# A change to a kernel

A Trainium2 kernel in raw Bass. Each change is traced through the code before it is run; then its result is given, and at the end why.

## The inputs

From the reference program:

~~~python
kernel_name = 'mk_sandwich_d1_jaxref_r4_a9b903'
_drawn_inputs = setup_inputs
def setup_inputs(seed: int=0):
    np.random.seed(seed)
    _w = jnp.asarray
    def _L0_attn_setup():
        import jax, jax.numpy as jnp
        import numpy as np
        N_HEADS = 16
        WINDOW = 64
        GLOBAL_IDX = np.array([0])
        def _global_local_mask(seq_len):
            i = jnp.arange(seq_len)[:, None]
            j = jnp.arange(seq_len)[None, :]
            g = jnp.asarray(GLOBAL_IDX)
            row_global = jnp.isin(jnp.arange(seq_len), g)
            allowed = (jnp.abs(i - j) <= WINDOW) | row_global[:, None] | row_global[None, :]
            return allowed
        key = jax.random.key(seed)
        ks = jax.random.split(key, 9)
        B, S, D = (1, 512, 256)
        w = 0.02
        return {'x': jax.random.normal(ks[0], (B, S, D), jnp.float32), 'Wq': jax.random.normal(ks[1], (D, D), jnp.float32) * w, 'bq': jnp.zeros((D,), jnp.float32), 'Wk': jax.random.normal(ks[2], (D, D), jnp.float32) * w, 'bk': jnp.zeros((D,), jnp.float32), 'Wv': jax.random.normal(ks[3], (D, D), jnp.float32) * w, 'bv': jnp.zeros((D,), jnp.float32), 'Wo': jax.random.normal(ks[4], (D, D), jnp.float32) * w, 'bo': jnp.zeros((D,), jnp.float32)}
    _L0_attn_in = _L0_attn_setup()
    def _L0_ffn_setup():
        import jax, jax.numpy as jnp
        import numpy as np
        B, N, D = (4, 512, 256)
        SPARSITY = 0.01
        key = jax.random.key(seed)
        k1, k2, k3 = jax.random.split(key, 3)
        x = jax.random.normal(k1, (B, N, D), dtype=jnp.float32)
        spatial = jax.random.normal(k2, (D, D), dtype=jnp.float32) * 0.02
        freq = jnp.fft.fft(spatial, axis=-1)
        k = int(D * SPARSITY)
        mag = jnp.abs(freq)
        kth = jax.lax.top_k(mag, k)[0][:, -1:]
        w_sparse = jnp.where(mag >= kth, freq, 0.0 + 0j)
        bias = jax.random.normal(k3, (D,), dtype=jnp.float32) * 0.01
        return {'x': x, 'w_freq_real': jnp.real(w_sparse).astype(jnp.float32), 'w_freq_imag': jnp.imag(w_sparse).astype(jnp.float32), 'bias': bias}
    _L0_ffn_in = _L0_ffn_setup()
    _d = {'L0_attn_x': _L0_attn_in['x'], 'L0_attn_Wq': _L0_attn_in['Wq'], 'L0_attn_bq': _L0_attn_in['bq'], 'L0_attn_Wk': _L0_attn_in['Wk'], 'L0_attn_bk': _L0_attn_in['bk'], 'L0_attn_Wv': _L0_attn_in['Wv'], 'L0_attn_bv': _L0_attn_in['bv'], 'L0_attn_Wo': _L0_attn_in['Wo'], 'L0_attn_bo': _L0_attn_in['bo'], 'L0_ffn_w_freq_real': _L0_ffn_in['w_freq_real'], 'L0_ffn_w_freq_imag': _L0_ffn_in['w_freq_imag'], 'L0_ffn_bias': _L0_ffn_in['bias']}
    _x0 = _d['L0_attn_x']
    _d['L0_attn_x'] = jax.random.normal(jax.random.fold_in(jax.random.key(seed), 1), (1, 4096, 256), dtype=_x0.dtype)
    del _x0
    return _d
def setup_inputs(seed=0):
    import zlib
    import numpy as np
    out = dict(_drawn_inputs(seed))
    spreads = {'L0_attn_bq': (0.0, 0.8),
     'L0_attn_bk': (0.0, 0.8),
     'L0_attn_bv': (0.0, 0.1),
     'L0_attn_bo': (0.0, 0.1)}
    factors = {'L0_attn_Wq': 7.05, 'L0_attn_Wk': 6.71, 'L0_ffn_bias': 7.063}
    for name, (base, spread) in spreads.items():
        noise = np.random.default_rng([zlib.crc32(name.encode()), seed]).standard_normal(out[name].shape)
        drawn = base * np.exp(spread * noise) if base else spread * noise
        out[name] = jnp.asarray(drawn.astype(out[name].dtype))
    for name, factor in factors.items():
        out[name] = (out[name] * factor).astype(out[name].dtype)
    return out
~~~

## The kernel

This version passes the check below. Parts that the changes do not touch are left out, as marked.

~~~python
from contextlib import ExitStack
import numpy as np
import concourse.bass as bass
from concourse import mybir
F32 = mybir.dt.float32
BF16 = mybir.dt.bfloat16
ALU = mybir.AluOpType
ACT = mybir.ActivationFunctionType
AX = mybir.AxisListType
S, D, H = 4096, 256, 16
DH = D // H
DV = DH + 1
WIN = 64
P = 128
EPS = 1e-5
NEG = -1e30
SCALE = DH ** -0.5
DC = D // P
NT = S // P
SP_ = S + 2 * WIN
C1 = 512
N1 = S // C1
B1 = C1 // P
C2 = 256
NF = S // C2
BF = C2 // P
KF = C2 + 2 * WIN
RING = 4
BODY = RING * BF
OUTS = (16 * (C1 // C2), 16)
FRAME_DMAS = 7
LEAD = 4
AW = 3 * WIN
NG = 4
QPARTS = (0, 0, 0, 1, 1, 2)
KPARTS = (0, 1, 2, 0, 1, 0)
R_PROD = 16 * len(QPARTS)
R_PAD = R_PROD
R_MAX = R_PROD + 1
K_MAXPASS = R_PAD + 1
K_PROB = R_MAX + 2
S_PV = 2
S_OV = NG + 1
S_T1 = 6
S_DIV = 7
S_T2 = 8
S_WO = 9
S_ST1 = 10
S_RT1 = 11
S_Z1 = 13
S_X1 = 13
S_ST2 = 14
S_RT2 = 15
S_H2 = 17
S_T3 = 18
S_FF = 19
S_ST3 = 19
S_RT3 = 20
S_Z3 = 25
S_RES = 26
S_OUT = 28
Q0_MAX = 17
Q0_ALL_MAX = 18
Q0_LESS = 19
Q0_EXP = 20
Q0_PV = 34
Q0_OWN = 35
Q0_SUM = 36
Q0_DIV = 37
assert Q0_DIV < NG * BODY + S_T2
def build(nc, x, Wq, bq, Wk, bk, Wv, bv, Wo, bo, w_re, w_im, ff_bias, ident_d, ident_b_d, mask_d, krows_d,
          cos_d, sin_d,
          nsin_d, own_head_d, out):
    q_parts = nc.dram_tensor("q_parts", [NF, 3, D, C2], BF16, kind="Internal").ap()
    k_parts = nc.dram_tensor("k_parts", [3, D, SP_], BF16, kind="Internal").ap()
    ident_b_d, mask_d, krows_d = (table.bitcast(BF16) for table in (ident_b_d, mask_d, krows_d))
    v_rows = nc.dram_tensor("v_rows", [SP_, H * DV], F32, kind="Internal").ap()
    ctx = ExitStack()
    with ctx:
        def sb(name, shape, dt=F32):
            return ctx.enter_context(nc.sbuf_tensor(name, shape, dt))
        def sem(name):
            return ctx.enter_context(nc.semaphore(name))
        ident = sb("ident", [P, P])
        ident_b = sb("ident_b", [P, P], BF16)
        mask_b = sb("mask_b", [P, 4 * WIN], BF16)
        wq, wk, wv, wo = (sb(n, [P, DC, D]) for n in ("wq", "wk", "wv", "wo"))
        mff = sb("mff", [P, DC, D])
        bqk = sb("bqk", [P, 2, DC])
        bv2 = sb("bv2", [P, 2, D])
        bo_all, bf_all = (sb(n, [P, D]) for n in ("bo_all", "bf_all"))
        wre, wim, cosm, sinm, nsin, grT, giT = (
            sb(n, [P, DC, D]) for n in ("wre", "wim", "cosm", "sinm", "nsin", "grT", "giT"))
        q_st = sb("q_st", [P, RING, H, C2], BF16)
        k_st = sb("k_st", [P, RING, H, KF], BF16)
        frame_in = [sem(f"frame_in{i}") for i in range(RING)]
        qk_out = [sem(f"qk_out{i}") for i in range(4)]
        v_out = [sem(f"v_out{i}") for i in range(2)]
        minus_half = sb("minus_half", [P, B1])
        psA = ctx.enter_context(nc.psum_tensor("psA", [P, 2, 512], F32))
        psB = [ctx.enter_context(nc.psum_tensor(f"psB{i}", [P, 512], F32)) for i in range(2)]
        psV = ctx.enter_context(nc.psum_tensor("psV", [P, 512], F32))
        psT = ctx.enter_context(nc.psum_tensor("psT", [P, 512], F32))
        psX = ctx.enter_context(nc.psum_tensor("psX", [P, 512], F32))
        psY = ctx.enter_context(nc.psum_tensor("psY", [P, 512], F32))
        s0 = sb("s0", [P, NT + 1, H])
        e0 = sb("e0", [P, NT + 1, 32])
        ones = sb("ones", [P, P])
        own_head = sb("own_head", [P, H])
        b = dict(locals())
        with ExitStack() as own:
            stage1(nc, own, b)
        with ExitStack() as own:
            stage2(nc, own, b)
def stage1_stored(eng, b):
    for w in range(2):
        eng.wait_ge(b["v_out"][w], 16 * (N1 // 2 + 1))
    for w in range(4):
        eng.wait_ge(b["qk_out"][w], OUTS[w % 2] * (N1 // 2 + 1))
def load_frame(sp, b, f, r):
    q_src = b["q_parts"][bass.ds(f, 1)].rearrange("a t (d h) n -> (a t) d (h n)", h=H)
    k_src = b["k_parts"][:, :, bass.ds(f * C2, KF)].rearrange("t (d h) n -> (t d) h n", h=H)
    for row, count, t in ((0, 3, 0), (3, 2, 1), (5, 1, 2)):
        sp.dma_start(b["q_st"][DH * row:DH * (row + count), r, :, :].rearrange("p h n -> p (h n)"),
                     q_src[t:t + 1].broadcast_to([count, DH, H * C2])).then_inc(b["frame_in"][r], 16)
    for row, count in ((0, 3), (3, 2), (5, 1)):
        sp.dma_start(b["k_st"][DH * row:DH * (row + count), r, :, :], k_src[0:DH * count]).then_inc(b["frame_in"][r], 16)
    sp.dma_start(b["k_st"][R_PAD:R_MAX + 2, r, :, :],
                 b["krows_d"][:, bass.ds(f * C2, KF)].rearrange("r (a n) -> r a n", a=1)
                 .broadcast_to([3, H, KF])).then_inc(b["frame_in"][r], 16)
def stage1(nc, own, b):
    def sb(name, shape, dt=F32):
        return own.enter_context(nc.sbuf_tensor(name, shape, dt))
    part = sb("part", [P, 2, 2, 3, DC, C1], BF16)
    vrow = sb("vrow", [P, 2, B1, H, DV])
    xc = sb("xc", [P, 2, B1, D])
    hc = sb("hc", [P, 2, B1, D])
    hT = sb("hT", [P, 2, DC, C1])
    full = sb("full", [P, 2, DC, C1])
    left = sb("left", [P, 2, 2, DC, C1])
    w_plain = sb("w_plain", [P, 2, DC, D])
    zb = sb("zb", [P, 3 * DC * WIN], BF16)
    zf = sb("zf", [WIN, H * DV])
    st1 = sb("st1", [P, B1, 6])
    mv1 = sb("mv1", [P, B1, 2])
    ve1 = sb("ve1", [P, B1])
    rs1 = sb("rs1", [P, B1])
    CREDIT = {"h_done": 2, "turned": 2, "hT_copied": 1, "part1_done": 2, "left_done": 2,
              "part3_done": 4, "v_done": 4, "v_copied": 2}
    s = {n: own.enter_context(nc.semaphore(n)) for n in (
        "stats_done", "aggr_done", "var_done", "rstd_done", "h_done", "turned", "hT_copied", "qk_done",
        "v_done", "part1_done", "left_done", "part2_done", "part3_done", "v_copied", "ones_set", "zeros_set", "half_set", "bias_set", "ordered", "g_done", "g_copied",
        "ident_in", "re_in", "im_in", "weights_in", "bias_in", "wv_in", "consts_in", "pads_out", "passed")}
    x_in = [own.enter_context(nc.semaphore(f"x_in{i}")) for i in range(2)]
    qk_out, v_out = b["qk_out"], b["v_out"]
    psQK = [[b["psB"][0], b["psB"][1]], [b["psX"], b["psY"]]]
    psG = [[b["psV"], b["psT"]], [b["psX"], b["psY"]]]
    psVV = [b["psV"], b["psT"]]
    block = own.enter_context(nc.Block())
    PAIRS = N1 // 2
    def after(eng, name, n):
        eng.wait_ge(s[name], n + CREDIT.get(name, 0))
    def apart(eng):
        eng.sem_inc(s["passed"], 1)
    def chunks(eng, body):
        with eng.Fori(0, PAIRS - 1) as i:
            for par in range(2):
                body(i * 2 + par, par, i, False)
        for par in range(2):
            body(N1 - 2 + par, par, PAIRS - 1, True)
    @block.sync
    def _(sp):
        for w in range(4):
            sp.sem_inc(qk_out[w], OUTS[w % 2])
        for w in range(2):
            sp.sem_inc(v_out[w], 16)
        for name, n in CREDIT.items():
            sp.sem_inc(s[name], n)
        def load(c, par):
            after(sp, "h_done", c - 1)
            sp.dma_start(xc[:, par, :, :],
                         b["x"][0, bass.ds(c * C1, C1), :].rearrange("(j p) d -> p j d", p=P)).then_inc(x_in[par], 16)
        def body(c, par, use, last):
            if not last:
                load(c + 2, par)
            elif par == 0:
                for f in (0, 1):
                    load_frame(sp, b, f, f)
            after(sp, "part3_done", c * 2 + 1)
            for i in range(C1 // C2):
                sp.dma_start(b["q_parts"][bass.ds(c * (C1 // C2) + i, 1)].rearrange("a t (o p) n -> p (a t o) n", p=P),
                             part[:, par, 0, :, :, i * C2:(i + 1) * C2].rearrange("p t o n -> p (t o) n"))\
                    .then_inc(qk_out[2 * par], 16)
            after(sp, "part3_done", c * 2 + 2)
            sp.dma_start(b["k_parts"][:, :, bass.ds(c * C1 + WIN, C1)].rearrange("t (o p) n -> p (t o) n", p=P),
                         part[:, par, 1, :, :, :].rearrange("p t o n -> p (t o) n")).then_inc(qk_out[2 * par + 1], 16)
            after(sp, "v_copied", c * 2 + 2)
            sp.dma_start(b["v_rows"][bass.ds(c * C1 + WIN, C1), :].rearrange("(j p) n -> p j n", p=P),
                         vrow[:, par, :, :, :].rearrange("p j h d -> p j (h d)")).then_inc(v_out[par], 16)
        def fetch(dst, src, signal):
            sp.dma_start(dst, src).then_inc(s[signal], 16)
        rows = "(c p) n -> p c n"
        for name, src in (("wre", "w_re"), ("cosm", "cos_d"), ("nsin", "nsin_d"), ("wim", "w_im"), ("sinm", "sin_d")):
            fetch(b[name][:, :, :], b[src].rearrange(rows, p=P), "im_in" if name in ("wim", "sinm") else "re_in")
            if name == "cosm":
                load(0, 0)
        fetch(b["ident"][:, :], b["ident_d"], "ident_in")
        for i, name in enumerate(("bq", "bk")):
            for c in range(DC):
                sp.dma_start(b["bqk"][:, i, c:c + 1], b[name].rearrange("(h d) -> d h", d=DH)[c * DH // DC:(c + 1) * DH // DC],
                             allow_slow_non_contiguous=True).then_inc(s["bias_in"], 16)
        for i, src in enumerate(("Wq", "Wk")):
            fetch(w_plain[:, i, :, :], b[src].rearrange(rows, p=P), "weights_in")
        fetch(b["wv"][:, :, :], b["Wv"].rearrange(rows, p=P), "wv_in")
        fetch(b["bv2"][:, :, :], b["bv"].rearrange("(a c n) -> a c n", a=1, c=1).broadcast_to([P, 2, D]), "wv_in")
        load(1, 1)
        fetch(b["wo"][:, :, :], b["Wo"].rearrange(rows, p=P), "consts_in")
        for dst, src in (("bo_all", "bo"), ("bf_all", "ff_bias")):
            fetch(b[dst][:, :], b[src].rearrange("(a n) -> a n", a=1).broadcast_to([P, D]), "consts_in")
        fetch(b["ident_b"][:, :], b["ident_b_d"], "consts_in")
        fetch(b["own_head"][:, :], b["own_head_d"], "consts_in")
        for i in range(2):
            fetch(b["mask_b"][:, i * 2 * WIN:(i + 1) * 2 * WIN], b["mask_d"], "consts_in")
        fetch(b["q_st"][R_PAD:R_PAD + 1, :, :, :].rearrange("p r h n -> p (r h) n"),
              b["krows_d"][1:2, 0:C2].rearrange("r (a n) -> r a n", a=1).broadcast_to([1, RING * H, C2]), "consts_in")
        sp.wait_ge(s["zeros_set"], 2)
        for at in (0, WIN + S):
            fetch(b["k_parts"][:, :, at:at + WIN].rearrange("t (c p) n -> p (t c) n", p=P),
                  zb[:, :].rearrange("p (t n) -> p t n", n=WIN), "pads_out")
            fetch(b["v_rows"][at:at + WIN, :], zf[:, :], "pads_out")
        sp.wait_ge(s["pads_out"], 16 * 4)
        chunks(sp, body)
        sp.wait_ge(s["consts_in"], 16 * 8)
    @block.vector
    def _(dve):
        def norm(c, par, use):
            dve.wait_ge(x_in[par], use * 16 + 16)
            for j in range(B1):
                nc.vector.bn_stats(st1[:, j, :], xc[:, par, j, :]).then_inc(s["stats_done"], 1)
            for j in range(B1):
                after(dve, "stats_done", c * B1 + j + 1)
                apart(dve)
                nc.vector.bn_aggr(mv1[:, j, :], st1[:, j, :]).then_inc(s["aggr_done"], 1)
            after(dve, "aggr_done", c * B1 + B1)
            nc.vector.tensor_scalar(ve1[:, :], mv1[:, :, 1], EPS, None, ALU.add).then_inc(s["var_done"], 1)
            after(dve, "rstd_done", c + 1)
            after(dve, "turned", c - 1)
            for j in range(B1):
# ... lines 249 to 281 left out
        def rstd(c):
            after(pool, "var_done", c + 1)
            nc.gpsimd.tensor_tensor(rs1[:, :], ve1[:, :], b["minus_half"][:, :], ALU.pow).then_inc(s["rstd_done"], 1)
        def body(c, par, use, last):
            if not (last and par == 1):
                rstd(c + 1)
            for w in range(2):
                after(pool, "part2_done", c * 2 + w + 1)
                nc.gpsimd.tensor_tensor(part[:, par, w, 2], left[:, par, w], part[:, par, w, 1], ALU.subtract)\
                    .then_inc(s["part3_done"], 1)
# ... lines 292 to 301 left out
        def hT_copy(c, par):
            after(act, "turned", c + 1)
            after(act, "v_done", c * 2 - 2)
            nc.scalar.copy(hT[:, par, :, :], b["psA"][:, :, :]).then_inc(s["hT_copied"], 1)
        def body(c, par, use, last):
            for w in range(2):
                act.wait_ge(s["qk_done"], c * 2 + w + 1)
                after(act, "left_done", c * 2 + w - 1)
                act.wait_ge(qk_out[2 * par + w], OUTS[w] * use + OUTS[w])
                for o in range(DC):
                    for dst in (full[:, w, o, :], part[:, par, w, 0, o, :]):
                        op = nc.scalar.activation(dst, psQK[w][o][:, :], ACT.Identity, bias=b["bqk"][:, w, o:o + 1],
                                                  scale=(SCALE, 1.0)[w])
                op.then_inc(s["part1_done"], 1)
            if not (last and par == 1):
                hT_copy(c + 1, 1 - par)
# ... lines 318 to 328 left out
        def turn(c, par):
            after(pe, "h_done", c + 1)
            after(pe, "hT_copied", c)
            for j in range(B1):
                for d in range(DC):
                    op = nc.tensor.transpose(b["psA"][:, d, j * P:(j + 1) * P], hc[:, par, j, d * P:(d + 1) * P],
                                             b["ident"][:, :])
            op.then_inc(s["turned"], 1)
# ... lines 337 to 371 left out
def stage2(nc, own, b):
    def sb(name, shape, dt=F32):
        return own.enter_context(nc.sbuf_tensor(name, shape, dt))
    q_st, k_st, frame_in = b["q_st"], b["k_st"], b["frame_in"]
    prob = sb("prob", [P, NG, 4, 2, P])
    x1 = sb("x1", [P, 4, D])
    att = sb("att", [P, 2, D])
# ... lines 379 to 382 left out
    res = sb("res", [P, 2, D])
    oslot = sb("oslot", [P, NG, P])
    v_st = sb("v_st", [P, RING, BF + 1, H, DV])
    k0 = sb("k0", [P, H], BF16)
# ... lines 387 to 411 left out
    TILES = (NT + 1) // 3
    v_all = [k_st[:, r, :, :].rearrange("p h n -> p (h n)").bitcast(F32)[:, 0:TILES * H * DV] for r in range(3)]
    CREDIT = {"a_read": 2, "exp_done": 2, "pv_done": 4, "ov_done": 1, "t1_done": 1, "osum_done": 2,
              "e2_done": 1, "e3_done": 3, "wo_done": 1, "ff_done": 1, "att_read": 1, "ff_read": 3,
              "eg_done": 2, "gp_done": 8, ("z_done", 0): 2, ("z_done", 1): 2, ("z_done", 2): 2}
    s = {n: own.enter_context(nc.semaphore(n)) for n in (
# ... lines 418 to 452 left out
    for n in ("stat_done", "aggr_done", "var_done", "rstd_done", "z_done"):
        for which in range(3):
            s[n, which] = own.enter_context(nc.semaphore(f"{n}{which}"))
    v_in = [own.enter_context(nc.semaphore(f"v_in{i}")) for i in range(RING)]
    x_in = [own.enter_context(nc.semaphore(f"xblock_in{i}")) for i in range(4)]
    shift_in = [own.enter_context(nc.semaphore(f"shift_in{i}")) for i in range(2)]
    out_st = [own.enter_context(nc.semaphore(f"out_st{i}")) for i in range(2)]
    v0_in = own.enter_context(nc.semaphore("v0_in"))
    block = own.enter_context(nc.Block())
    BODIES = NT // BODY
    SLOTS = NG * BODY
    def after(eng, name, n):
        eng.wait_ge(s[name], n + CREDIT.get(name, 0))
    def apart(eng):
        eng.sem_inc(s["passed"], 1)
    def bodies(eng, step):
        for slot in range(SLOTS):
            step(slot, 0, True, False)
        with eng.Fori(1, BODIES - 1) as i:
            for slot in range(SLOTS):
                step(slot, i, False, False)
        for slot in range(SLOTS + S_OUT + 1):
            step(slot, BODIES - 1, False, True)
    def main(slot):
        return divmod(slot, NG) if slot < SLOTS else None
    def at(slot, offset, first, last):
        k, rest = divmod(slot - offset, NG)
        return k if rest == 0 and k < BODY + (last and offset >= S_T2) and (k >= 0 or not first) else None
    def before(k, mine, other, last):
        n = (NG * k + mine - other) // NG + 1
        return min(n, BODY + 1) if last else n
    def ahead(k, last):
        return not last or k + LEAD < BODY
    def late(slot, last):
        return last and slot >= NG * (BODY - LEAD)
    def residuals(eng, compute, slot, i, first, last):
        base = i * BODY
# ... lines 490 to 505 left out
    def _(sp):
# ... lines 507 to 511 left out
        def load_v(f, r):
            sp.dma_start(v_st[:, r, :, :, :].rearrange("p t h d -> p t (h d)"),
                         b["v_rows"][bass.ds(f * C2, (BF + 1) * P), :].rearrange("(t p) n -> p t n", p=P))\
                .then_inc(v_in[r], 16)
        def load_x(n, k):
            sp.dma_start(xin[:, k % 4, :], b["x"][0, bass.ds(n * P, P), :]).then_inc(x_in[k % 4], 16)
        def place_shifts(i, kf):
            after(sp, "shT_done", i * RING + kf + 1)
            for part in range(2):
                sp.dma_start(q_st[R_MAX + part:R_MAX + part + 1, kf % RING, :, :],
                             shiftT[part * H:part * H + H, kf % 2, :]).then_inc(shift_in[kf % 2], 16)
        def step(slot, i, first, last):
            base = i * BODY
            if main(slot):
                k, g = main(slot)
                if k % 2 == 0 and g == 2:
                    if ahead(k, last) or k == LEAD:
                        place_shifts(i, (k + LEAD) // BF - 1)
            k = at(slot, S_OV + 1, first, last)
            if k is not None and k % BF == BF - 1 and (not last or k < 0):
                after(sp, "b_done", 8 * (base + k) + 8)
# ... lines 533 to 565 left out
    def _(pe):
# ... lines 567 to 592 left out
        def query0(r, j):
            for h in range(H):
                op = nc.tensor.matmul(b["psA"][:, 0, 2 * AW + H + h:2 * AW + H + h + 1],
                                      k_st[0:R_PROD, r, h, j * P:j * P + P], q0[0:R_PROD, h:h + 1],
                                      start=True, stop=True)
            return op
        def turn_shifts(i, km):
            kf = km // BF - 1
            after(pe, "shift_step", 6 * (i * RING + kf) + 4)
            for j in range(BF):
                op = nc.tensor.transpose(
                    b["psA"][0:2 * H, 1, 2 * AW + j * WIN:2 * AW + (j + 1) * WIN].bitcast(BF16),
                    hilo[:, kf % 2, j, :, :].rearrange("p a h -> p (a h)"), b["ident_b"][:, :])
            return op
        def scores(n, k, u):
            r, j = k // BF % RING, k % BF
            after(pe, "exp_done", 8 * n + u - 1)
            for hh in range(2):
                for t in range(2):
                    c = (hh * 2 + t) * P
                    op = nc.tensor.matmul(b["psB"][u % 2][:, c:c + P],
                                          k_st[0:K_PROB, r, 2 * u + hh, (j + t) * P:(j + t + 1) * P],
                                          q_st[0:K_PROB, r, 2 * u + hh, j * P:j * P + P], start=True, stop=True)
            op.then_inc(s["b_done"], 1)
        def values(n, k, g):
            r, j = k // BF % RING, k % BF
            after(pe, "sel_done", 8 * n + 2 * g + 2)
            if g == 0:
                after(pe, "ov_done", n)
            for t in range(2):
                for hq in range(4):
                    op = nc.tensor.matmul(b["psV"][32 * hq:32 * hq + DV, g * P:g * P + P], v_st[:, r, j + t, 4 * g + hq, :],
                                          prob[:, g, hq, t, :], start=(t == 0), stop=(t == 1), skip_group_check=True)
            op.then_inc(s["pv_done"], 1)
        def step(slot, i, first, last):
            base = i * BODY
            if main(slot):
# ... lines 630 to 645 left out
                scores(n, k, 2 * g + 1)
            if slot - S_PV < SLOTS and not (first and slot < S_PV):
                k, g = divmod(slot - S_PV, NG)
                values(base + k, k, g)
            if (k := at(slot, S_T3, first, last)) is not None:
                n = base + k
                after(pe, ("z_done", 1), n + 1)
                after(pe, "e3_done", n)
                after(pe, "e2_done", base + before(k, S_T3, S_T2, last))
                for c in range(DC):
                    op = nc.tensor.transpose(b["psX"][:, D + c * P:D + c * P + P], h2[:, k % 2, c * P:c * P + P], b["ident"][:, :])
                op.then_inc(s["t3_done"], 1)
            if (k := at(slot, S_FF, first, last)) is not None:
                n = base + k
                after(pe, "e3_done", n + 1)
                after(pe, "ff_read", n)
                after(pe, "att_read", base + before(k, S_FF, S_WO, last))
                for c in range(DC):
                    op = nc.tensor.matmul(b["psY"][:, D:2 * D], h2T[:, c, :], b["mff"][:, c, :], start=(c == 0), stop=(c == DC - 1))
                op.then_inc(s["ff_done"], 1)
            if (k := at(slot, S_T1, first, last)) is not None:
                n = base + k
                after(pe, "ov_done", n + 1)
                after(pe, "osum_done", n)
                for g in range(NG):
                    op = nc.tensor.transpose(b["psT"][:, g * P:g * P + P], oslot[:, g, :], b["ident"][:, :])
                op.then_inc(s["t1_done"], 1)
            if (k := at(slot, S_T2, first, last)) is not None:
                n = base + k
                after(pe, "on_done", n + 1)
                after(pe, "e2_done", n)
                after(pe, "e3_done", base + before(k, S_T2, S_T3, last))
                for c in range(DC):
                    op = nc.tensor.transpose(b["psX"][:, c * P:c * P + P], on[:, k % 2, c * P:c * P + P], b["ident"][:, :])
# ... lines 680 to 690 left out
            if last and slot == Q0_SUM:
# ... lines 692 to 694 left out
                nc.tensor.matmul(b["psA"][:, 1, 0:H * DV], b["ones"][:, :], q0_own[:, :, :].rearrange("p h d -> p (h d)"),
                                 start=True, stop=True).then_inc(s["q0_sum"], 1)
            if (k := at(slot, S_WO, first, last)) is not None:
                n = base + k
                after(pe, "e2_done", n + 1)
                after(pe, "att_read", n)
                after(pe, "ff_read", base + before(k, S_WO, S_FF, last))
                for c in range(DC):
                    op = nc.tensor.matmul(b["psY"][:, 0:D], oT[:, c, :], b["wo"][:, c, :], start=(c == 0), stop=(c == DC - 1))
                op.then_inc(s["wo_done"], 1)
        terms = [(o, i, c) for o in range(DC) for i in range(2) for c in range(DC)]
        for m in range(LEAD):
            for u in range(2 * NG):
                maxima(0, m, u)
                if m == 0:
# ... lines 710 to 718 left out
    def _(dve):
        def take_maxima(i, km, u):
            m, j, fp, bank = i * BODY + km, km % BF, km // BF % 2, u % 2
            after(dve, "a_done", 8 * m + u + 1)
            if u == 0:
                nc.vector.tensor_copy(gsc[:, fp, j, :], b["psA"][:, 0, 2 * AW:2 * AW + H])
                take_query0(m)
            if u == 5 and km % BF == 0 and km > 0:
                copy_shifts(i, km)
            nc.vector.tensor_reduce(out=nmax[:, fp, j, 2 * u:2 * u + 2],
                                    in_=b["psA"][:, bank, 0:2 * AW].rearrange("p (h k) -> p h k", h=2),
                                    axis=AX.X, op=ALU.max, negate=True).then_inc(s["a_read"], 1)
        def take_query0(m):
            return nc.vector.tensor_copy(b["s0"][:, bass.ds(m, 1), :].rearrange("p a h -> p (a h)"),
                                         b["psA"][:, 0, 2 * AW + H:2 * AW + 2 * H])
        def copy_shifts(i, km):
            kf = km // BF - 1
            dve.wait_ge(shift_in[kf % 2], (i * (RING // 2) + kf // 2 + 1) * 32)
            return nc.vector.tensor_copy(shiftT[:, kf % 2, :], b["psA"][0:2 * H, 1, 2 * AW:512].bitcast(BF16))\
                .then_inc(s["shT_done"], 1)
# ... lines 739 to 755 left out
        def statistics(*norms):
            for n, k, which, rows in norms:
                nc.vector.bn_stats(st[:, which, k % 2, :], rows).then_inc(s["stat_done", which], 1)
            for n, k, which, rows in norms:
                after(dve, ("stat_done", which), n + 1)
                apart(dve)
                nc.vector.bn_aggr(mv[:, which, k % 2, :], st[:, which, k % 2, :]).then_inc(s["aggr_done", which], 1)
            for n, k, which, rows in norms:
                after(dve, ("aggr_done", which), n + 1)
                nc.vector.tensor_scalar(ve[:, which, k % 2:k % 2 + 1], mv[:, which, k % 2, 1:2], EPS, None, ALU.add)\
                    .then_inc(s["var_done", which], 1)
        def normalise(n, k, which, dst, rows):
            p = k % 2
            after(dve, ("rstd_done", which), n + 1)
            nc.vector.tensor_scalar(dst, rows, mv[:, which, p, 0:1], rs[:, which, p:p + 1], ALU.subtract, ALU.mult)\
                .then_inc(s["z_done", which], 1)
        def step(slot, i, first, last):
            base = i * BODY
            if main(slot):
# ... lines 775 to 784 left out
                if g == 0 and (k - 1 + LEAD) % BF == BF - 1 and not (first and k == 0) and (k == 0 or ahead(k - 1, last)):
                    find_shifts(i, k - 1 + LEAD)
            if (k := at(slot, S_DIV, first, last)) is not None:
                n, p = base + k, k % 2
                after(dve, "t1_done", n + 1)
# ... lines 790 to 826 left out
            if (k := at(slot, S_ST3, first, last)) is not None:
# ... lines 828 to 831 left out
                norms.append((n, k, 2, yff[:, p, :]))
            if (k := at(slot, S_ST1, first, last)) is not None:
                n, p = base + k, k % 2
                after(dve, "wo_done", n + 1)
# ... lines 836 to 859 left out
        for m in range(LEAD):
            for u in range(2 * NG):
                take_maxima(0, m, u)
            if m % BF == BF - 1:
# ... lines 864 to 867 left out
    def _(act):
        def key0(f, kf):
            after(act, "shift_step", 6 * f + 6)
            after(act, "gp_done", 2 * f - 6)
            nc.scalar.activation(eglob[:, kf % RING], earg[:, kf % 2], ACT.Exp).then_inc(s["eg_done"], 1)
        def step(slot, i, first, last):
            base = i * BODY
            if main(slot):
                k, g = main(slot)
                n = base + k
                for u in (2 * g, 2 * g + 1):
# ... lines 879 to 881 left out
                    nc.scalar.activation(prob[:, g, 2 * (u % 2):2 * (u % 2) + 2, :, :].rearrange("p h t n -> p (h t n)"),
                                         b["psB"][u % 2][:, :], ACT.Exp).then_inc(s["exp_done"], 1)
            if (k := at(slot, S_OV, first, last)) is not None and k % BF == BF - 1 and (k < 0 or ahead(k, last)):
                key0(i * RING + (k + LEAD) // BF, (k + LEAD) // BF)
            if (k := at(slot, S_OV, first, last)) is not None:
                n = base + k
                after(act, "pv_done", 4 * n + 4)
# ... lines 889 to 894 left out
            if (k := at(slot, S_T3, first, last)) is not None:
# ... lines 896 to 898 left out
                nc.scalar.copy(h2T[:, :, :].rearrange("p c n -> p (c n)"), b["psX"][:, D:2 * D]).then_inc(s["e3_done"], 1)
            if (k := at(slot, S_T2, first, last)) is not None:
                n = base + k
                after(act, "t2_done", n + 1)
# ... lines 903 to 913 left out
    def _(pool):
        def rstd(k, i, which):
            n, p = i * BODY + k, k % 2
            after(pool, ("var_done", which), n + 1)
            nc.gpsimd.tensor_tensor(rs[:, which, p:p + 1], ve[:, which, p:p + 1], b["minus_half"][:, 0:1], ALU.pow)\
                .then_inc(s["rstd_done", which], 1)
        def step(slot, i, first, last):
# ... lines 921 to 928 left out
            if not late(slot, last):
                residuals(pool, nc.gpsimd, slot, i, first, last)
            if (k := at(slot, S_T1, first, last)) is not None:
                n, p = base + k, k % 2
                after(pool, "eg_done", i * RING + k // BF + 1)
# ... lines 934 to 954 left out
_INS = ["L0_attn_x", "L0_attn_Wq", "L0_attn_bq", "L0_attn_Wk", "L0_attn_bk", "L0_attn_Wv", "L0_attn_bv",
        "L0_attn_Wo", "L0_attn_bo", "L0_ffn_w_freq_real", "L0_ffn_w_freq_imag", "L0_ffn_bias"]
def constants():
# ... lines 958 to 966 left out
    def bf16(a):
        return (a.astype(np.float32).view(np.uint32) >> 16).astype(np.uint16)
    return {"ident": np.eye(P, dtype=np.float32), "ident_b": bf16(np.eye(P)), "mask": bf16(mask), "krows": bf16(krows),
            "cos": np.cos(angle).astype(np.float32), "sin": np.sin(angle).astype(np.float32),
            "nsin": -np.sin(angle).astype(np.float32), "own_head": np.tile(np.eye(32, H, dtype=np.float32), (P // 32, 1))}
def kernel(**inputs):
# ... lines 973 to 976 left out
    for name, a in [(n, inputs[n]) for n in _INS] + list(constants().items()):
        a = np.ascontiguousarray(a)
        arrays[f"in_{name}"] = a
        args.append(nc.dram_tensor(f"in_{name}", a.shape, mybir.dt.from_np(a.dtype), kind="ExternalInput").ap())
    out = nc.dram_tensor("out", (1, S, D), F32, kind="ExternalOutput").ap()
# ... lines 982 to 985 left out
~~~

## The check

Each version is built for the chip and then run in the instruction-level simulator with its race detector on. The run must end, and the outputs must be finite and agree with the reference within bounds. A version can fail by a data race, a semaphore race, a deadlock, NaN or inf, wrong values, a read of memory that it has not written, or a refusal by the build. The simulator fills memory that was never written with NaN and refuses most reads of bytes that still belong to an earlier tile. The race detector takes semaphore waits and drains, with what follows from them, as order. Queue order serves between TensorE's matmuls and transposes, except in the row-tile case below; on another engine it does not order a compute instruction's write after an earlier compute instruction's read, whatever the distance. It also counts as data races, when nothing orders them, two engines on one PSUM bank and 32-partition quadrant, reads included; two matmuls from different row tiles of one tiling mode into one bank and quadrant; and two Pool instructions in which different Q7 cores both read or both write the same 16 partitions, the cores being counted from each operand's start partition. A wait on an engine's compute instruction covers its earlier compute instructions. Most reads of SBUF or PSUM bytes last written under another tensor's name are refused, padding included.

## Change 1, to the kernel above

~~~diff
--- before.py
+++ after.py
@@ -39,13 +39,13 @@
 R_MAX = R_PROD + 1
 K_MAXPASS = R_PAD + 1
 K_PROB = R_MAX + 2
-S_PV = 2
-S_OV = NG + 1
-S_T1 = 6
-S_DIV = 7
-S_T2 = 8
-S_WO = 9
-S_ST1 = 10
+S_PV = 3
+S_OV = NG + 2
+S_T1 = 7
+S_DIV = 8
+S_T2 = 9
+S_WO = 10
+S_ST1 = 11
 S_RT1 = 11
 S_Z1 = 13
 S_X1 = 13
~~~

### Trace

1. The diff has one hunk, in the stage 2 slot offsets.
   - S_PV goes 2 to 3. It touches `values`, psV, prob and pv_done.
   - S_OV goes 5 to 6. It touches the ACT evacuation of psV (ov_done), `key0` and the SP branch at S_OV + 1.
   - S_T1 goes 6 to 7 (psT, oslot, t1_done), and a Pool branch uses it too.
   - S_DIV goes 7 to 8 (psT read, `on`).
   - S_T2 goes 8 to 9 (psX columns 0:D, e2_done), and it is also the threshold in `at` and a term of the assert.
   - S_WO goes 9 to 10 (psY columns 0:D, wo_done).
   - S_ST1 goes 10 to 11 (DVE read of psY, att_read).
   - S_RT1 = 11 and every later offset stay as they were. BODY = 8, NG = 4 and SLOTS = 32.

2. S_PV: does exp overwrite prob before `values` has read it? prob has NG = 4 groups. Group g of block k is written at slot 4k+g, read by PE at 4k+g+3 and rewritten at 4k+g+4. PE therefore issues the read one slot before the rewrite. The wait on the ACT side is in the left-out lines 879 to 881. In PE's own order, `scores` of slot s+4 comes after `values` of slot s+3, so no cycle arises from prob.

3. S_OV against psV: group 3 of block k is multiplied at slot 4k+6. ACT waits `after(act, "pv_done", 4 * n + 4)` at 4k+6, after the exps of that slot. PE's `scores` precede `values` in the same slot and need only earlier exps. The next block's group 0 is at 4k+7 with `after(pe, "ov_done", n)`, which ACT supplied at 4k+6. The distances equal the old ones, so psV closes.

4. T1, DIV and T2: PE at 4k+7 waits ov_done n+1, supplied at 4k+6. DVE at 4k+8 waits t1_done n+1. PE at 4k+9 waits on_done n+1, from the DIV slot 4k+8. These run forward. For the extra block, `offset >= S_T2` still excludes 7 and 8 and includes 9, as 6, 7 and 8 behaved before. T2 with k = 8 is at slot 41, and the assert reads 37 < 41.

5. psX is shared by T2 and T3, so `before` is recomputed.
   - T3 asks e2_done for (4k+18-9)//4+1 = k+3. Block k+2 has its T2 at slot 4k+17, before 4k+18, and ACT copies it in that slot. This wait is met.
   - T2 asks e3_done for (4k+9-18)//4+1 = k-2. The latest T3 before slot 4k+9 is block k-3, and credit 3 covers the early trips.
   The counts equal the old ones.

6. psY is shared by WO (columns 0:D) and FF (columns D:2D).
   - WO asks ff_read for (4k+10-19)//4+1 = k-2. Block k-3 has its FF at 4k+7, which is earlier, so this holds.
   - FF asks `after(pe, "att_read", base + before(k, S_FF, S_WO, last))`, that is (4k+19-10)//4+1 = k+3.
   - The WO of block k+2 is at slot 4k+18, issued already. Its reader is DVE's ST1 of block k+2, now at slot 4(k+2)+11 = 4k+19. It was at 4k+18.
   So the read that frees psY for FF has moved into FF's own slot.

7. Is anything ahead of that read on DVE waiting for FF? S_ST3 = 19 also, so ST3 of block k falls at slot 4k+19. In the DVE step the order is `if (k := at(slot, S_ST3, first, last)) is not None:`, then lines 828 to 831, then `norms.append((n, k, 2, yff[:, p, :]))`, and only then the S_ST1 branch with `after(dve, "wo_done", n + 1)`. Before the change the two branches never met in one slot: 10 leaves remainder 2 and 19 leaves remainder 3. With 11 both leave remainder 3.

8. By hand for the first body, slot 19:
   - PE T3 of block 0 was at slot 18 with e2_done 3. The T2 of block 2 was at slot 17, so it is met.
   - PE WO of block 2 was at slot 18, needing att_read 2. Block 1's ST1 is at slot 15, so it is met.
   - PE FF of block 0 is at slot 19, needing real att_read 3 (blocks 0, 1 and 2). The credit of 1 is preloaded and also added by `after`, so it gives no slack.
   - DVE at slot 19 enters ST3 of block 0. The rows are yff, the result of FF in psY columns D:2D. ST3 must first obtain ff_done 1 directly, or wait for another engine that did.
   - DVE ST1 of block 2, which would bring att_read to 3, comes after it in the same instruction stream.
   PE waits for DVE's ST1, DVE waits in ST3 for PE's FF, and neither goes on.

9. How much rests on unseen lines? Lines 828 to 831 are left out, and so is the att_read increment after line 835. The printed ST1 branch takes its wo_done wait on DVE, which makes DVE the natural reader of psY there. ST3 appends yff, whose value exists only after the FF of the same block at offset 19. A cross-engine wait must therefore precede its `bn_stats`. The place that could spare the kernel is a wait deferred past ST1, and the printed layout, with fetch first and `norms.append` last, speaks against it. The same meeting recurs at slots 23, 27 and so on, and no ordering of arrivals avoids it. ScalarE and VectorE are strict FIFO by the Trainium skill's PSUM page, so DVE cannot take ST1 early.

10. Would dropping the wait be harmless in the old code and mask this? No: the att_read wait keeps PE's write away from DVE's read in one bank. The PSUM page of the Trainium skill calls such an overlap a collision even in disjoint columns. It is a real wait and stays in force.

11. The remaining places, briefly. RT1 on Pool at slot 4k+11 waits var_done from DVE ST1 in the same slot, a forward wait across engines. Z1 at 4k+13 is still later. Q0_PV = 34 now shares a slot with the last group's `values` (31+3) and with OV of block 7 (28+6). The query-0 lines are largely left out, and this is met only in the last body, long after slot 19. DIV of block 7 at slot 36 still precedes Q0_DIV at 37.

12. Weighing: the psY cycle at slot 19 of the first body comes first and holds on every schedule. Possible query-0 trouble near slot 34 of the final body would not be reached. The forecast is that PE stops at the FF of block 0 on att_read while DVE stops at ST3 of block 0, and the run deadlocks.

Verdict before the run: it deadlocks (chance of passing: 5 in 100).

### Result

The version deadlocked.

~~~text
DeadlockException: Deadlock detected!
simulate(): machine quiescent with 15 timeline(s) still parked — deadlock:
  Core 0: PE waits for DVE, DVE waits for PE.
  The program has branches, so an instruction said to be still to come may never run.
  Core 0: PE is stuck at I-2563 (Matmult, kernel.py:664): att_read (Sem160) is 3 and must be >= 4. DVE I-6561 (TensorTensor, kernel.py:837) would add 1, but comes 3 instructions after I-6557, where DVE is stuck; 22 more instructions would add to it.
  Core 0: DVE is stuck at I-6557 (EventSemaphore, just before kernel.py:831): ff_done (Sem164) is 1 and must be >= 2. PE I-2564 (Matmult, kernel.py:664) would add 1, but comes 1 instruction after I-2563, where PE is stuck; 24 more instructions would add to it.
  Core 0: ACT is stuck at I-8472 (EventSemaphore, just before kernel.py:882): b_done (Sem147) is 40 and must be >= 41. PE I-2614 (Matmult, kernel.py:613) would add 1, but comes 48 instructions after I-2563, where PE is stuck; 151 more instructions would add to it.
  Core 0: SP is stuck at I-944 (DMACopy, kernel.py:517): x1_done (Sem161) is 2 and must be >= 3. PL I-9516 (TensorTensor, kernel.py:497) would add 1, but comes 12 instructions after I-9498, where
~~~

## Trying a fix

Steps 6 to 8 found this. PE's att_read of 3 against 4 is, less the credit, two reads of three; DVE's ff_done of 1 against 2 is no FF. `S_ST1 = 11` set it off: the repair tried here brings that read before slot 19, as offset 10 does.

~~~diff
--- before.py
+++ after.py
@@ -46,5 +46,5 @@
 S_T2 = 9
 S_WO = 10
-S_ST1 = 11
+S_ST1 = 10
 S_RT1 = 11
 S_Z1 = 13
~~~

ST1 of block k+2 returns to slot 4k+18, before FF and ST3 of block k. It now shares its slot with WO, as ST3 shares one with FF; PE issues WO after T3, whose printed waits look to earlier slots, so no new cycle shows. The other six offsets keep their shift. The risk is the last body, where Q0_PV = 34 meets the last `values` and OV of block 7 on left-out lines. Likely their waits cover it. Chance of passing: 77 in 100.

The patched version passed the check.

The run confirms that the meeting of ST1 and ST3 was the fault; the patched version was not run on a chip. The patch cures it: every wait stays, and six of the seven shifts stand. It gives up the later ST1 and the slot between WO and ST1. The forecast's "Likely their waits cover it" guessed at left-out lines; the simulator found nothing wrong there, which does not show what those lines say.

## Why change 1 failed

The deciding rule comes from the code and the message: an increment behind a wait in one stream cannot release that wait's own producer. Before the change `S_ST1 = 10` kept the two branches in different slots. With `S_WO = 9` FF already asked for (19 - 9)//4 + 1 = 3, but ST1 of block 2 fell in slot 18, before ST3. A chip would hang too: the waits are real, and the PSUM page calls the VectorE queue strict FIFO.

The trace in hindsight. The forecast was right, by the real cause. Steps 6 to 8 decided it: the att_read count of 3 for block 0's FF, and ST3 written ahead of ST1 in slot 19.

Step 9 rested on left-out lines for the ff_done wait and the att_read increment; the result settles both, with I-6557 ahead of I-6561. Step 2 left the ACT waits before the exps open. Step 11's query-0 doubt was not reached in the failing run. The patched version keeps that meeting, the last `values` and the OV of block 7 in slot 34 with `Q0_PV = 34`, and passes, so it was no fault there.

To carry over. When a stage offset of a slot-scheduled pipeline moves, recompute the order of the branches on each engine, by slot and, within a shared slot, as written, and check that no wait stands ahead of an increment that the awaited producer itself needs. A `before` count that stays the same does not show this when the freeing read has moved into the producer's slot or past it.
